# A change to a kernel

A Trainium2 kernel in raw Bass. Each change is traced through the code before it is run; then its result is given, and at the end why.

## The inputs

From the reference program:

~~~python
kernel_name = 'mk_flamingo_gated_d1_seqx_r4_3a1bd9'
~~~

The reference program's inputs, by name, type and shape:

~~~text
x: float32 [16, 256, 256]
ctx_1024: float32 [16, 77, 256]
g_xattn: float32 [1]
g_ffn: float32 [1]
L0_xattn_gamma_media: float32 [256]
L0_xattn_beta_media: float32 [256]
L0_xattn_gamma_lat: float32 [256]
L0_xattn_beta_lat: float32 [256]
L0_xattn_Wq: float32 [256, 1024]
L0_xattn_bq: float32 [1024]
L0_xattn_Wkv: float32 [256, 2048]
L0_xattn_bkv: float32 [2048]
L0_xattn_Wo: float32 [1024, 256]
L0_xattn_bo: float32 [256]
L0_ffn_router_weight: float32 [8, 256]
L0_ffn_correction_bias: float32 [8]
L0_ffn_w_gate: float32 [8, 256, 128]
L0_ffn_w_up: float32 [8, 256, 128]
L0_ffn_w_down: float32 [8, 128, 256]
L0_ffn_sw_gate: float32 [256, 128]
L0_ffn_sw_up: float32 [256, 128]
L0_ffn_sw_down: float32 [128, 256]
~~~

## The kernel

This version passes the check below. Parts that the changes do not touch are left out, as marked.

~~~python
from contextlib import ExitStack
from itertools import islice
import concourse.bass as bass
from concourse import mybir
F32 = mybir.dt.float32
F32R = mybir.dt.float32r
ALU = mybir.AluOpType
ACT = mybir.ActivationFunctionType
AX = mybir.AxisListType
P = 128
EPS = 1e-5
BATCH, TOK, DIM = 16, 256, 256
MEDIA = 77
HEADS, DH = 8, 128
INNER = HEADS * DH
KEYS = TOK + MEDIA
KPAD = KEYS + 1
FC = DIM // P
TT = TOK // P
# ... lines 20 to 22 left out
SCALE = float(DH) ** -0.5
EXP, I = 8, 128
RAW = 3 * FC * INNER + HEADS * DIM
RAW_DMAS = 8
TILES = BATCH * TT
RANKS = 2
SH = 2 * I
GUW = FC * EXP * 2 * I
ROWS = BATCH * TOK
REGION = P + ROWS
HDR = 4
ROW1 = HDR + DIM
PAIR = 2 * ROW1
FAR = 100000
ROUTED = BATCH - 3
# ... lines 38 to 47 left out
def attention(nc, t, x_all, ident, raw, load_ffn, k):
    with ExitStack() as ctx:
        def sb(name, shape, dt=F32):
            return ctx.enter_context(nc.sbuf_tensor(name, shape, dt))
        def ps(name, shape):
            return ctx.enter_context(nc.psum_tensor(name, shape, F32))
        def sem(name):
            return ctx.enter_context(nc.semaphore(name))
# ... lines 56 to 64 left out
        PIECES = ((1, 0), (0, 0), (2, 0), (2, 1), (0, 1), (1, 1), (3, 0), (3, 1))
# ... lines 66 to 92 left out
        ctx_in = sb("ctx_in", [MEDIA, DIM])
# ... lines 94 to 161 left out
        vec_in, media_in = sem("vec_in"), sem("media_in")
# ... lines 163 to 167 left out
        stats_ready, rstd_ready, rstd_step, z_ready = sem("stats_ready"), sem("rstd_ready"), sem("rstd_step"), sem("z_ready")
# ... lines 169 to 182 left out
        ordered, paired = sem("ordered"), sem("paired")
# ... lines 184 to 203 left out
        def _(sp):
# ... lines 205 to 208 left out
            for name, rows in (("gamma_lat", FC), ("beta_lat", FC), ("gamma_media", FC), ("beta_media", FC),
# ... lines 210 to 212 left out
                row += rows
# ... lines 214 to 217 left out
            for n, (which, half) in enumerate(PIECES):
# ... lines 219 to 221 left out
                if n == 2:
                    sp.dma_start(x_all[:, TT:2 * TT, :], x_tiles[:, TT:2 * TT, :]).then_inc(x_in[1], 16)
            sp.wait_ge(z_ready, 3)
            sp.dma_start(ctx_in[:, :], t["ctx_1024"][1]).then_inc(media_in, 16)
            sp.dma_start(x_all[:, 2 * TT:, :], x_tiles[:, 2 * TT:, :]).then_inc(x_in[2], 16)
# ... lines 227 to 239 stand in the diff
                sp.wait_ge(x2lo_ready, b - 2)
                for part, turned in ((0, x2t_hi), (1, x2t_lo)):
                    sp.dma_start(k.turned[part, bass.ds(b - 3, 1), :, :].rearrange("o p n -> (o p) n"), turned[:, :].bitcast(F32)).then_inc(x2t_out, 16)
            sp.wait_ge(x2t_out, 16 * 2 * ROUTED)
            sp.wait_ge(qk_projected, 2 * STEPS)
            for d in range(2):
                for part, w in ((0, k.w_hi), (1, k.w_lo)):
                    sp.dma_start(k.near_slot(w, d).bitcast(F32), k.turned[part, d]).then_inc(k.kept_in[d], 16)
        @block.gpsimd
        def _(pool):
            pool.memset(ident[:, :], 0.0).then_inc(id_ready, 1)
# ... lines 251 to 347 left out
            def step(b, h):
# ... lines 349 to 374 left out
                if h == 4:
                    rows = x_all[:, bass.ds(TT * b, TT), :]
# ... lines 377 to 422 left out
        def _(act):
# ... lines 424 to 436 left out
            def normalise(b, i):
                act.wait_ge(rstd_ready, b + 1)
                _wait(act, tok_turned, FC * b)
                if i < TT:
                    rows = x_all[:, bass.ds(TT * b + i, 1), :].rearrange("p o d -> p (o d)")
                    act.activation(z[:, i, :], rows, ACT.Identity, bias=rs[:, 3, i:i + 1], scale=rs[:, 1, i:i + 1]).then_inc(z_ready, 1)
                else:
                    act.activation(z[0:MEDIA, i, :], ctx_in[:, :], ACT.Identity, bias=rs[0:MEDIA, 3, i:i + 1],
                                   scale=rs[0:MEDIA, 1, i:i + 1]).then_inc(z_ready, 1)
            def turned_tokens(b, c, bank=ps_v):
                act.wait_ge(tok_turned, FC * b + c + 1)
                _wait(act, lnlo_ready, b)
                act.activation(lnf[:, c, 0:TOK], bank[:, 0:TOK], ACT.Identity, bias=gb[:, 1, c:c + 1],
                               scale=gb[:, 0, c:c + 1]).then_inc(tok_scaled, 1)
# ... lines 451 to 904 left out
        def _(pe):
# ... lines 906 to 981 left out
            def route2(b, s):
# ... lines 983 to 986 left out
                for i in range(TT):
                    for c in range(FC):
                        at = c * TOK + i * P
# ... lines 990 to 1080 left out
def sparse_ffn(nc, t, x_all, ident, k):
    with ExitStack() as ctx:
        def sb(name, shape, dt=F32):
            return ctx.enter_context(nc.sbuf_tensor(name, shape, dt))
        def ps(name, shape):
            return ctx.enter_context(nc.psum_tensor(name, shape, F32))
        def sem(name):
            return ctx.enter_context(nc.semaphore(name))
        DUOS = TILES // TT
        LATE = DUOS - ROUTED
        CHUNK = TT * LATE
        LATE0 = TT * ROUTED
        XTILES = TILES + EXP - 3
        XDUOS = RANKS * XTILES // TT
        UNITS = DUOS + XDUOS
# ... lines 1096 to 1107 stand in the diff
        tgf, before, sooner = k.tgf, k.before, k.sooner
        mhalf = sb("mhalf_f", [P, TT])
        eps = sb("eps_f", [P, TT])
        var_e = sb("var_e", [P, TT])
        tri_r, ones_r, base, infos = k.tri_r, k.ones_r, k.base, k.infos
# ... lines 1113 to 1119 stand in the diff
        ht_hi = sb("ht_hi", [P, 2, TOK], F32R)
        ht_lo = sb("ht_lo", [P, 2, TOK], F32R)
# ... lines 1122 to 1139 left out
        thr = sb("thr", [P, ROWS // P])
        tile_no = sb("tile_no", [P, 1])
        part_no = sb("part_no", [P, 1])
        in_half = sb("in_half", [P, 1])
        iota_i = sb("iota_i", [P, 64], mybir.dt.int32)
        n8 = sb("n8", [P, EXP])
        over = k.spare[:, 768:1024].rearrange("p (e n) -> p e n", e=EXP)
        nt = sb("nt", [P, EXP])
        prior = sb("prior", [P, EXP, EXP])
        cum = sb("cum", [P, EXP])
        jin = sb("jin", [P, EXP])
        below = sb("below", [P, EXP])
        mine = sb("mine", [P, EXP])
        natural = sb("natural", [P, EXP])
        first = sb("first", [P, EXP])
        facts = sb("facts", [P, 3, EXP])
        mine_facts = sb("mine_facts", [P, 3, EXP])
        region0 = sb("region0", [P, EXP])
        table = sb("table", [P, 3])
        diag = k.w_hi[:, 3840:3840 + P]
        octal = k.spare[:, 1024:1152].rearrange("p (m n) -> p m n", n=PACK)
        pack_f = sb("pack_f", [P, RANKS * PACKS])
# ... lines 1162 to 1167 stand in the diff
        resid_more = k.spent[:, KEEP * TT * ROW1:(KEEP + 1) * TT * ROW1].rearrange("p (j w) -> p j w", w=ROW1)
        by_rank = (k.d0, k.d1)
        pairs = tuple(region.rearrange("(n k) w -> n (k w)", k=2) for region in by_rank)
# ... lines 1171 to 1173 left out
        ps_h = ps("ps_h", [P, 512])
# ... lines 1175 to 1185 left out
        h_turned, hthi_ready, htlo_ready = sem("f_h_turned"), sem("f_hthi"), sem("f_htlo")
        down_done, resid_ready = sem("f_down"), sem("f_resid")
# ... lines 1188 to 1218 stand in the diff
        def resid_slot(r):
            return resid[:, TT * (r % NR):TT * (r % NR) + TT, :] if r % NR < NR_OWN else resid_more[:, :, :]
        def turned_slot(w, d):
            return kept_slot(w, d) if d < ROUTED else late_slot(w, d - ROUTED)
        def kept_loaded(d):
            if d < 2:
                return kept_in[d], 32
            s, use = (d - 2) % FAR_SLOTS, (d - 2) // FAR_SLOTS + 1
# ... lines 1227 to 1238 stand in the diff
            return sum(waits_for_sum(m) for m in range(n))
        def stash_slot(tile):
# ... lines 1241 to 1246 left out
        def sent_at_once(tile):
            return TT * sum(not waits_for_sum(n) for n in range(tile // TT)) + tile % TT
        def out_slot(tile):
            return divmod(sent_at_once(tile), NY)[::-1]
        def y_uses(y, end):
            return sum(not waits_for_sum(tile // TT) and sent_at_once(tile) % NY == y for tile in range(end))
        block = ctx.enter_context(nc.Block())
        @block.sync
# ... lines 1255 to 1268 stand in the diff
                elif d < 4:
# ... lines 1270 to 1285 stand in the diff
                    sp.wait_ge(sent_late[1], 16 * CHUNK)
                    starts = []
                    for tile in ahead:
                        slot_free(tile)
                        starts.append(start_of(tile))
                        fetch(tile, starts[-1], slice(0, ROW1))
# ... lines 1292 to 1309 stand in the diff
        @block.gpsimd
        def _(pool):
# ... lines 1312 to 1317 left out
            pool.memset(resid[:, :, DIM:], 0.0).then_inc(pads, 1)
            pool.memset(yout[:, :, DIM:], 0.0).then_inc(pads, 1)
            pool.memset(late[:, :, ROW1 + DIM:], 0.0).then_inc(pads, 1)
            pool.iota(row_id[:, :], pattern=[[P, TILES]], base=0, channel_multiplier=1).then_inc(masks, 1)
            pool.iota(iota_i[:, 0:ROWS // P], pattern=[[P, ROWS // P]], base=0, channel_multiplier=0).then_inc(masks, 1)
            pool.iota(iota_i[:, 32:32 + EXP], pattern=[[REGION, EXP]], base=0, channel_multiplier=0).then_inc(masks, 1)
# ... lines 1324 to 1350 left out
            def head_late():
                pool.wait_ge(route, ROUTE)
                pool.wait_ge(late_placed, 1)
                pool.wait_ge(zlate_ready, CHUNK)
                pool.tensor_copy(late[:, :, 0:HDR], infos[:, LATE0:TILES, 0:HDR]).then_inc(late_placed, 1)
                pool.wait_ge(late_placed, 2)
            def send_late(n, tiles):
                region, limit, width = ((pairs[0], EXP * REGION - 1, PAIR), (k.d1[:, :], 2 * EXP * REGION - 1, ROW1))[n]
                for j in tiles:
                    if n == 0:
                        pool.wait_ge(resid_ready, UNIT[ROUTED + j // TT] + 1)
                    pool.indirect_dma_start(region, bass.IndirectOffsetOnAxis(ap=to_late[:, j, n:n + 1], axis=0), late[:, j, 0:width],
                                            None, bounds_check=limit, oob_is_err=False).then_inc(sent_late[n], 16)
            for n in range(EARLY_LO, EARLY):
# ... lines 1365 to 1373 stand in the diff
                region, limit, width = ((k.d1, 2 * EXP * REGION - 1, ROW1), (out, ROWS - 1, DIM))[rank_no]
                pool.wait_ge(e_to, tile + 1)
                pool.wait_ge(e_y, tile + 1)
                if waits_for_sum(tile // TT):
                    rows, gone = stash[:, stash_slot(tile), 0:width], stash_sent
                else:
                    y = out_slot(tile)[0]
                    rows, gone = yout[:, y, 0:width], y_sent[y]
# ... lines 1382 to 1387 stand in the diff
            def normalise_late(j):
                tile = LATE0 + j
                if tile >= TILES - TT:
                    act.wait_ge(shift_ready, 1)
                act.activation(late[:, j, HDR:ROW1], x_all[:, tile, :], ACT.Identity, bias=k.shift[:, tile:tile + 1],
                               scale=k.rstd[:, tile:tile + 1]).then_inc(zlate_ready, 1)
# ... lines 1394 to 1401 left out
            def logit_parts():
                act.wait_ge(late_routed, LATE)
                act.activation(lparts[:, :, :], ps_c[:, 0:CHUNK * 2 * EXP].rearrange("p (i n) -> p i n", i=CHUNK),
                               ACT.Copy).then_inc(late_logits, 1)
            def logit_gate():
                act.wait_ge(late_logits, 2)
                act.activation(tl[:, :, :], logits[:, :, :], ACT.Tanh, scale=0.5).then_inc(late_logits, 1)
# ... lines 1409 to 1414 left out
            def hidden_hi(n):
                act.wait_ge(h_turned, n + 1)
                if n >= 2:
# ... lines 1418 to 1424 stand in the diff
                act.wait_ge(x_turned, LATE + n + 1)
                act.wait_ge(gu_done, DUOS + n - 1)
                act.activation(k.near_slot(k.w_hi, n % 2), ps_x[:, (LATE + n) % 2, :], ACT.Copy).then_inc(xthi_ready, 1)
            def e_address(n):
# ... lines 1429 to 1438 stand in the diff
                if n == KEPT_FROM[1]:
                    act.wait_ge(stash_sent, 16 * TT * KEEP)
                for i in range(TT):
# ... lines 1442 to 1448 stand in the diff
                    normalised(g + 1)
                if 0 <= g + 1 - DUOS < XDUOS and g >= DUOS:
                    e_tokens_hi(g + 1 - DUOS)
                if g < UNITS:
                    gate(g)
# ... lines 1454 to 1460 stand in the diff
                    e_stash(g - 2 - DUOS)
                if g < LATE:
# ... lines 1463 to 1469 left out
                if g in DOWN_AT:
                    split_hi(DOWN_AT[g])
        @block.vector
        def _(dve):
# ... lines 1474 to 1492 left out
            def residual(g):
                d = ORDER[g]
                dve.wait_ge(down_done, g + 1)
                if d < ROUTED:
# ... lines 1497 to 1503 left out
                    rows = resid_slot(r)[:, :, 0:DIM]
                else:
                    rows = late[:, TT * (d - ROUTED):TT * (d - ROUTED) + TT, ROW1:ROW1 + DIM]
# ... lines 1507 to 1519 left out
            def routing():
# ... lines 1521 to 1597 left out
                def r_place():
                    dve.wait_ge(counted, 1)
                    dve.wait_ge(route, r0 + 23)
                    dve.tensor_tensor(place[:, :, :, :], ps_c[:, 0:CHUNK * SLOT].rearrange("p (i k e) -> p i k e", i=CHUNK, k=RANKS),
                                      base[:, :].rearrange("p (k e) -> p k e", k=RANKS).unsqueeze(1)
                                      .to_broadcast([P, CHUNK, RANKS, EXP]), ALU.add).then_inc(route, 1)
                    dve.wait_ge(route, r0 + 24)
                    dve.tensor_tensor(base[:, :], ps_c[:, CHUNK * SLOT:(CHUNK + 1) * SLOT], base[:, :], ALU.add).then_inc(route, 1)
# ... lines 1606 to 1608 left out
                def r_dest():
                    dve.wait_ge(route, r0 + 26)
                    dve.tensor_reduce(info[:, :, 4:6], place[:, :, :, :], AX.X, ALU.add).then_inc(route, 1)
                def r_dest_int():
                    dve.wait_ge(route, r0 + 27)
                    dve.tensor_copy(to_late[:, :, 0], info[:, :, 4]).then_inc(route, 1)
                    dve.tensor_scalar(info[:, :, 3], info[:, :, 5], 2.0, 1.0, ALU.mult, ALU.add).then_inc(route, 1)
# ... lines 1616 to 1621 stand in the diff
                        part = slice(n * HALF, (n + 1) * HALF)
                        dve.wait_ge(route, ROUTE)
# ... lines 1624 to 1678 stand in the diff
                dve.wait_ge(octal_set, PACK + 2)
                dve.tensor_copy(pack_r[:, :], pack_f[:, :]).then_inc(octal_set, 1)
            dve.tensor_scalar(to_r[:, 0:LATE0], infos[:, 0:LATE0, 4], 2.0, 1.0, ALU.mult, ALU.add).then_inc(to_r_ready, 1)
# ... lines 1682 to 1685 left out
            def e_tokens_lo(n):
                dve.wait_ge(xthi_ready, LATE + n + 1)
                dve.tensor_tensor(k.near_slot(k.w_lo, n % 2), ps_x[:, (LATE + n) % 2, :], k.near_slot(k.w_hi, n % 2).bitcast(F32),
                                  ALU.subtract).then_inc(xtlo_ready, 1)
            def e_output(n):
# ... lines 1691 to 1711 stand in the diff
                    e_tokens_lo(g + 1 - DUOS)
                for _ in range(a):
                    pending.pop(0)()
                if g < UNITS:
                    hidden(g)
                for _ in range(b):
                    pending.pop(0)()
# ... lines 1719 to 1722 left out
                for _ in range(c):
                    pending.pop(0)()
                if 0 <= g - 1 < DUOS:
                    residual(g - 1)
                if g - 2 >= DUOS:
# ... lines 1728 to 1733 stand in the diff
                    e_tokens_lo(0)
                if g in DOWN_AT:
                    split_lo(DOWN_AT[g])
        @block.tensor
        def _(pe):
            def turn_late(j):
# ... lines 1740 to 1742 left out
                for c in range(FC):
                    for i in range(TT):
                        mm = pe.transpose(ps_x[:, j % 2, c * TOK + i * P:c * TOK + (i + 1) * P],
                                          late[:, TT * j + i, HDR + c * P:HDR + (c + 1) * P], ident[:, :])
                mm.then_inc(x_turned, 1)
            def route_late(j):
                pe.wait_ge(xtlo_ready, j + 1)
                for i in range(TT):
                    for c in range(FC):
                        at = c * TOK + i * P
# ... lines 1753 to 1775 left out
            def shared_down(g):
                pe.wait_ge(h_done, g + 1)
                if g >= 2:
                    pe.wait_ge(resid_ready, g - 1)
                for i in range(TT):
                    mm = pe.matmul(ps_o[:, g % 2, i * DIM:(i + 1) * DIM], by_rows(g)[:, i * P:(i + 1) * P], sd[:, :],
                                   start=True, stop=True)
                mm.then_inc(down_done, 1)
            def count():
# ... lines 1785 to 1788 left out
                for i in range(CHUNK):
                    mm = pe.matmul(ps_c[:, (i + 1) * SLOT:(CHUNK + 1) * SLOT], ones_r[:, :],
# ... lines 1791 to 1796 stand in the diff
                pe.wait_ge(octal_set, PACK + 3)
                pe.matmul(ps_c[:, 0:P], ones_r[:, :], diag[:, :], start=True, stop=True)
                pe.transpose(ps_c[0:1, 256:256 + P], table[:, 0:1], ident[:, :])
                pe.matmul(ps_c[0:1, 256 + P:256 + P + RANKS * PACKS], which_r[:, :], pack_r[:, :], start=True, stop=True)\
# ... lines 1801 to 1815 stand in the diff
                pe.wait_ge(xtlo_ready, LATE + n + 1)
                pe.wait_ge(h_done, DUOS + n - 1)
                x_hi, x_lo = k.near_slot(k.w_hi, n % 2), k.near_slot(k.w_lo, n % 2)
                for i in range(TT):
                    e = which[i]
                    m = 0
                    for c in range(FC):
                        at = c * TOK + i * P
                        for x, w in ((x_hi, gu_hi), (x_hi, gu_lo), (x_lo, gu_hi)):
                            mm = pe.matmul(ps_g[:, n % 2, i * TOK:(i + 1) * TOK], x[:, at:at + P],
                                           w[:, c, bass.ds(e, 1), :].rearrange("p o n -> p (o n)"), start=m == 0, stop=m == 3 * FC - 1)
# ... lines 1827 to 1849 left out
            for g in range(UNITS + 2):
# ... lines 1851 to 1855 left out
                if 0 <= n < XDUOS:
                    known[n] = []
                    for tile in range(TT * n, TT * n + TT):
                        rank_no, j = divmod(tile, XTILES)
# ... lines 1860 to 1876 left out
                if 0 <= g - 1 < LATE:
# ... lines 1878 to 1888 stand in the diff
    for k_no, name in enumerate(("sw_gate", "sw_up")):
# ... lines 1890 to 1892 left out
    for c in range(FC):
        rows = slice(c * P, (c + 1) * P)
        for k_no, name in enumerate(("w_gate", "w_up")):
            engine.dma_start(raw_gu[:, c, :, k_no * I:(k_no + 1) * I],
                             t["L0_ffn_" + name][:, rows, :].rearrange("e p i -> p e i")).then_inc(k.raw_in, 16)
    engine.dma_start(raw_dn[:, :, :], t["L0_ffn_w_down"].rearrange("e p d -> p e d")).then_inc(k.raw_in, 16)
def build(nc, t):
    with ExitStack() as ctx:
        def sb(name, shape, dt=F32):
            return ctx.enter_context(nc.sbuf_tensor(name, shape, dt))
        x_all = sb("x_all", [P, TILES, DIM])
        ident = sb("ident", [P, P])
# ... lines 1905 to 1909 left out
        k.before = sb("before", [P, EXP, EXP])
# ... lines 1911 to 1916 left out
        k.base0 = sb("base0", [P, SLOT])
        k.base = sb("base", [P, SLOT])
# ... lines 1919 to 1924 left out
        k.near_slot = lambda w, s: w[:, INNER * 2 + s * TT * DIM:INNER * 2 + (s + 1) * TT * DIM]
# ... lines 1926 to 1928 left out
        def weights(kind, part):
            if part == "raw":
                at = {"gu": 0, "sh": GUW, "dn": GUW + FC * SH, "sd": GUW + FC * SH + EXP * DIM}[kind]
# ... lines 1932 to 1935 left out
            else:
# ... lines 1937 to 1939 left out
                at = {"sh": 3 * INNER, "sd": 3 * INNER + FC * SH, "dn": 6 * INNER}[kind]
# ... lines 1941 to 1973 left out
~~~

## The check

Each version is built for the chip and then run in the instruction-level simulator with its race detector on. The run must end, and the outputs must be finite and agree with the reference within bounds. A version can fail by a data race, a semaphore race, a deadlock, NaN or inf, wrong values, a read of memory that it has not written, or a refusal by the build. The simulator fills memory that was never written with NaN and refuses most reads of bytes that still belong to an earlier tile. The race detector takes semaphore waits and drains, with what follows from them, as order. Queue order serves between TensorE's matmuls and transposes, except in the row-tile case below; on another engine it does not order a compute instruction's write after an earlier compute instruction's read, whatever the distance. It also counts as data races, when nothing orders them, two engines on one PSUM bank and 32-partition quadrant, reads included; two matmuls from different row tiles of one tiling mode into one bank and quadrant; and two Pool instructions in which different Q7 cores both read or both write the same 16 partitions, the cores being counted from each operand's start partition. A wait on an engine's compute instruction covers its earlier compute instructions. Most reads of SBUF or PSUM bytes last written under another tensor's name are refused, padding included.

## Change 1, to the kernel above

~~~diff
--- before.py
+++ after.py
@@ -227,13 +227,13 @@
             sp.wait_ge(wlo_ready, len(DVE_LO))
             sp.wait_ge(wlo_pool, len(POOL_LO))
             load_ffn(sp)
+            sp.wait_ge(z_ready, 3 * 2)
+            sp.dma_start(ctx_in[:, :], t["ctx_1024"][2]).then_inc(media_in, 16)
             sp.wait_ge(empty_ready, 2)
             for region in (k.d0, k.d1):
                 pairs = region.rearrange("(n k) w -> n k w", k=2)
                 for e in range(EXP):
                     sp.dma_start(pairs[e * REGION:e * REGION + P, :, :], rowz[:, :, :]).then_inc(empty_out, 16)
-            sp.wait_ge(z_ready, 3 * 2)
-            sp.dma_start(ctx_in[:, :], t["ctx_1024"][2]).then_inc(media_in, 16)
             with sp.Fori(3, BATCH) as b:
                 sp.wait_ge(z_ready, 3 * b)
                 sp.dma_start(ctx_in[:, :], t["ctx_1024"][bass.ds(b, 1)].rearrange("o j d -> (o j) d")).then_inc(media_in, 16)
@@ -1096,12 +1096,15 @@
         HALF = P // RANKS
         PACK = 8
         PACKS = HALF // PACK
-        NB, NY, NR, NR_OWN = 16, 7, 6, 5
+        NB, NX, NY, NR, NR_OWN = 28, 16, 7, 6, 5
+        NU = NB // TT
+        SPLIT = (16, 21)
         KEEP = 4
         KEPT_FROM = (0, XTILES // TT)
         OUT_AT = {2: (0, 1), 3: (2, 3, 4, 5), 4: (6, 7, 8, 9),
                   18: (36,), 20: (37, 38), 21: (39, 40, 41, 42), 22: (43, 44, 45)}
         FAR_SLOTS = 3
+        FIRST = SPLIT[0]
         gu_hi, gu_lo, dn_hi, dn_lo = k.weights("gu", "hi"), k.weights("gu", "lo"), k.weights("dn", "hi"), k.weights("dn", "lo")
         sh_hi, sh_lo, sd = k.weights("sh", "hi"), k.weights("sh", "lo"), k.weights("sd", "raw")
         bias_half = sb("bias_half", [P, EXP])
@@ -1113,7 +1116,8 @@
         row_id = sb("row_id", [P, TILES], mybir.dt.int32)
         late = sb("late", [P, CHUNK, PAIR])
         resid = sb("resid", [P, NR_OWN * TT, ROW1])
-        xin = sb("xin", [P, NB, PAIR])
+        xin = sb("xin", [P, NX, PAIR])
+        xin_more = x_all[:, 0:LATE0, :].rearrange("p t d -> p (t d)")[:, 0:(NB - NX) * PAIR].rearrange("p (s w) -> p s w", w=PAIR)
         yout = sb("yout", [P, NY, ROW1])
         silu = sb("silu", [P, TT, I])
         act_h = sb("act_h", [P, 2, TT, I])
@@ -1162,6 +1166,20 @@
         pack_r = sb("pack_r", [P, RANKS * PACKS], F32R)
         which_r = sb("which_r", [P, 1], F32R)
         tab_row = sb("tab_row", [1, P + RANKS * PACKS], mybir.dt.int32)
+        first_half = sb("first_half", [P, 1])
+        nfull = sb("nfull", [P, EXP])
+        tfull = sb("tfull", [P, EXP])
+        cfull = sb("cfull", [P, EXP])
+        jfull = sb("jfull", [P, EXP])
+        room = sb("room", [P, EXP])
+        bfull = sb("bfull", [P, EXP])
+        sfull = sb("sfull", [P, EXP])
+        gone = sb("gone", [P, EXP])
+        past = sb("past", [P, EXP])
+        own_full = sb("own_full", [P, 2, EXP])
+        table_full = sb("table_full", [P, 2])
+        which_full = sb("which_full", [P, 1], F32R)
+        tab_full = sb("tab_full", [1, RANKS * PACKS + P], mybir.dt.int32)
         skip = k.spare[:, 1152:1280]
         to_row = sb("to_row", [P, RANKS * XTILES], mybir.dt.int32)
         stash = k.spent[:, 0:KEEP * TT * ROW1].rearrange("p (j w) -> p j w", w=ROW1)
@@ -1188,31 +1206,31 @@
         sent = [sem(f"f_sent{n}") for n in range(NR)]
         sent_late = [sem(f"f_sent_late{n}") for n in range(RANKS)]
         octal_set = sem("f_octal")
+        full = sem("f_full")
         tab, facts_ready, turned_tab, tab_ready, skip_ready = sem("f_tab"), sem("f_facts"), sem("f_turned_tab"), sem("f_tab_ready"), sem("f_skip")
         kept_in = k.kept_in
-        row_in = [sem(f"x_row_in{s}") for s in range(NB)]
+        row_in = [sem(f"x_row_in{u}") for u in range(NU)]
         y_sent = [sem(f"x_y_sent{s}") for s in range(NY)]
         e_y, e_to = sem("x_y"), sem("x_to")
         stashed, stash_sent = sem("x_stashed"), sem("x_stash_sent")
         ROUTE = 30
-        ORDER = list(range(6)) + list(range(ROUTED, DUOS)) + list(range(6, ROUTED))
+        ORDER = list(range(DUOS))
         UNIT = {d: g for g, d in enumerate(ORDER)}
         SENT = [d for d in ORDER if d < ROUTED]
-        DOWN = (3, 0, 1, 2)
-        DOWN_AT = {8: 0, 13: 1, 14: 2, 15: 3}
-        LATE_AFTER = 5
-        READ_AHEAD = 6
-        SUMS_THEN_ROWS = ((8, 2), (4, 4), (4, 4))
+        DOWN = (2, 0, 1, 3)
+        DOWN_AT = {12: 0, 13: 1, 14: 2, 16: 3}
+        FULL_AT, FULL_READ_AT = 4, 4
+        FULL_MADE, FULL_TURNED, FULL_READ = 18, 19, 20
         COUNT_AT, TABLE_AT, READ_AT = 7, 11, 12
-        STEPS_AT = {4: (1, 0, 0), 5: (2, 2, 2), 6: (2, 2, 2), 7: (2, 2, 1), 8: (2, 2, 2), 9: (2, 2, 2), 10: (2, 2, 0)}
+        STEPS_AT = {1: (0, 0, 3), 2: (1, 1, 2), 3: (1, 1, 2), 4: (1, 0, 0), 5: (2, 2, 2), 6: (2, 2, 2), 7: (2, 2, 1), 8: (2, 2, 2), 9: (2, 2, 2), 10: (2, 2, 1)}
         def down_weights(n, part):
             return k.weights("dn", part)[:, 2 * DOWN[n]:2 * DOWN[n] + 2, :]
         silu_flat = silu[:, :, :].rearrange("p i n -> p (i n)")
         def by_rows(g):
             return act_h[:, g % 2, :, :].rearrange("p i n -> p (i n)")
         def kept_slot(w, d):
-            if d < 2 or d >= ROUTED - 2:
-                return k.near_slot(w, d if d < 2 else d - (ROUTED - 2))
+            if d < 2:
+                return k.near_slot(w, d)
             return k.far_slot(w, (d - 2) % FAR_SLOTS)
         def late_slot(w, j):
             return k.near_slot(w, j) if j < 2 else k.far_slot(w, FAR_SLOTS)
@@ -1227,12 +1245,18 @@
             return kept_in[s], 32 * (use + (s < 2))
         def uses(tile, ring):
             return tile // ring + 1
+        def xin_slot(tile):
+            at = tile % NB
+            return xin[:, at, :] if at < NX else xin_more[:, at - NX, :]
         def split_fetch(tile):
-            return tile % XTILES < NB
-        def fetches(tile):
-            return sum(1 + split_fetch(n) for n in range(tile % NB, tile, NB)) + 1
-        def fetches_with_sum(tile):
-            return fetches(tile) + split_fetch(tile)
+            return tile % XTILES < SPLIT[tile // XTILES]
+        def sums_apart(n):
+            return sum(split_fetch(TT * n + i) for i in range(TT))
+        def fetched(n):
+            return sum(TT + sums_apart(m) for m in range(n % NU, n, NU)) + TT
+        def fetched_with_sum(tile):
+            n = tile // TT
+            return fetched(n) + sums_apart(n) if split_fetch(tile) else fetched(n)
         def waits_for_sum(n):
             return any(first <= n < first + KEEP for first in KEPT_FROM)
         def stash_no(n):
@@ -1255,14 +1279,16 @@
         def _(sp):
             def start_of(tile):
                 rank_no, j = divmod(tile, XTILES)
+                if tile < FIRST:
+                    at = RANKS * PACKS + tile
+                    return sp.value_load(tab_full[0:1, at:at + 1], min_val=0, max_val=EXP * REGION - P)
                 return sp.value_load(tab_row[0:1, rank_no * HALF + j:rank_no * HALF + j + 1], min_val=0, max_val=EXP * REGION - P)
             def slot_free(tile):
                 if tile >= NB:
                     sp.wait_ge(e_y, tile - NB + 1)
                     sp.wait_ge(e_to, tile - NB + 1)
             def fetch(tile, start, columns):
-                s = tile % NB
-                sp.dma_start(xin[:, s, columns], pairs[tile // XTILES][bass.ds(start, P), columns]).then_inc(row_in[s], 16)
+                sp.dma_start(xin_slot(tile)[:, columns], pairs[tile // XTILES][bass.ds(start, P), columns]).then_inc(row_in[tile // TT % NU], 16)
             for d in range(2, ROUTED):
                 if d >= 2 + FAR_SLOTS:
                     sp.wait_ge(gu_done, UNIT[d - FAR_SLOTS] + 1)
@@ -1270,16 +1296,14 @@
                     sp.wait_ge(kept_in[d - 2], 32)
                 for part, w in ((0, k.w_hi), (1, k.w_lo)):
                     sp.dma_start(kept_slot(w, d).bitcast(F32), k.turned[part, d]).then_inc(kept_in[(d - 2) % FAR_SLOTS], 16)
-            sp.wait_ge(tab_ready, 1)
+            sp.wait_ge(full, FULL_READ)
             for rank_no in range(RANKS):
-                ahead = range(rank_no * XTILES, rank_no * XTILES + NB)
+                ahead = range(rank_no * XTILES, rank_no * XTILES + SPLIT[rank_no])
                 if rank_no == 0:
-                    starts = [start_of(tile) for tile in ahead[:READ_AHEAD]]
-                    sp.wait_ge(sent_late[0], 16 * CHUNK)
-                    for n, tile in enumerate(ahead):
-                        if n >= READ_AHEAD:
-                            starts.append(start_of(tile))
-                        fetch(tile, starts[n], slice(0, ROW1))
+                    starts = []
+                    for tile in ahead:
+                        starts.append(start_of(tile))
+                        fetch(tile, starts[-1], slice(0, ROW1))
                     for n in range(NR):
                         sp.wait_ge(sent[n], 16 * TT * len(range(n, ROUTED, NR)))
                 else:
@@ -1292,18 +1316,16 @@
                     for y in range(NY):
                         sp.wait_ge(y_sent[y], 16 * y_uses(y, XTILES))
                     sp.wait_ge(stash_sent, 16 * (TT * KEEP + 1))
-                sums, whole = iter(zip(ahead, starts)), iter(range(rank_no * XTILES + NB, (rank_no + 1) * XTILES))
-                def fetch_whole(tile):
+                for tile, start in zip(ahead, starts):
+                    sp.wait_ge(row_in[tile // TT % NU], 16 * fetched(tile // TT))
+                    fetch(tile, start, slice(ROW1, PAIR))
+                for tile in range(rank_no * XTILES + SPLIT[rank_no], (rank_no + 1) * XTILES):
+                    if tile == FIRST:
+                        sp.wait_ge(tab_ready, 1)
+                        sp.wait_ge(sent_late[0], 16 * CHUNK)
+                        sp.wait_ge(resid_ready, ROUTED)
                     slot_free(tile)
                     fetch(tile, start_of(tile), slice(0, PAIR))
-                for n_sums, n_whole in SUMS_THEN_ROWS:
-                    for tile, start in islice(sums, n_sums):
-                        sp.wait_ge(row_in[tile % NB], 16 * fetches(tile))
-                        fetch(tile, start, slice(ROW1, PAIR))
-                    for tile in islice(whole, n_whole):
-                        fetch_whole(tile)
-                for tile in whole:
-                    fetch_whole(tile)
             for y in range(NY):
                 sp.wait_ge(y_sent[y], 16 * y_uses(y, RANKS * XTILES))
             sp.wait_ge(stash_sent, 16 * RANKS * TT * KEEP)
@@ -1365,9 +1387,8 @@
                 split_lo(n)
             for r in range(ROUTED):
                 send(r)
-                if r == LATE_AFTER:
-                    head_late()
-                    send_late(0, range(CHUNK))
+            head_late()
+            send_late(0, range(CHUNK))
             send_late(1, range(CHUNK))
             def send_row(tile):
                 rank_no = tile // XTILES
@@ -1382,6 +1403,8 @@
                 pool.indirect_dma_start(region[:, :], bass.IndirectOffsetOnAxis(ap=to_row[:, tile:tile + 1], axis=0), rows,
                                         None, bounds_check=limit, oob_is_err=False).then_inc(gone, 16)
             for tile in range(RANKS * XTILES):
+                if tile == XTILES:
+                    pool.drain()
                 send_row(tile)
         @block.scalar
         def _(act):
@@ -1418,7 +1441,7 @@
                     act.wait_ge(down_done, DUOS + n - 1)
                 act.activation(ht_hi[:, n % 2, :], ps_h[:, 0:TOK], ACT.Copy).then_inc(hthi_ready, 1)
             def split_hi(n):
-                last_in_slot = UNIT[DUOS - 1] if n == 0 else UNIT[ROUTED - 6 + n]
+                last_in_slot = UNIT[(ROUTED - 3, ROUTED - 2, ROUTED - 1, DUOS - 1)[n]]
                 act.wait_ge(gu_done, last_in_slot + 1)
                 act.activation(down_weights(n, "hi"), down_weights(n, "raw"), ACT.Copy).then_inc(whi_ready, 1)
             def e_tokens_hi(n):
@@ -1429,10 +1452,12 @@
                 for i in range(TT):
                     tile = TT * n + i
                     rank_no, j = divmod(tile, XTILES)
-                    s = tile % NB
-                    act.wait_ge(row_in[s], 16 * fetches(tile))
+                    act.wait_ge(row_in[n % NU], 16 * fetched(n))
                     col = rank_no * HALF + j
-                    act.activation(to_row[:, tile:tile + 1], xin[:, s, 3 - rank_no:4 - rank_no], ACT.Identity,
+                    if tile < FIRST:
+                        act.activation(to_row[:, tile:tile + 1], xin_slot(tile)[:, 3 - rank_no:4 - rank_no], ACT.Copy).then_inc(e_to, 1)
+                        continue
+                    act.activation(to_row[:, tile:tile + 1], xin_slot(tile)[:, 3 - rank_no:4 - rank_no], ACT.Identity,
                                    bias=skip[:, col:col + 1]).then_inc(e_to, 1)
             def e_stash(n):
                 act.wait_ge(down_done, DUOS + n + 1)
@@ -1442,7 +1467,7 @@
                     tile = TT * n + i
                     rank_no = tile // XTILES
                     act.activation(stash[:, stash_slot(tile), 0:DIM], ps_o[:, n % 2, i * DIM:(i + 1) * DIM], ACT.Copy,
-                                   scale=xin[:, tile % NB, rank_no:rank_no + 1]).then_inc(stashed, 1)
+                                   scale=xin_slot(tile)[:, rank_no:rank_no + 1]).then_inc(stashed, 1)
             normalised(0)
             for g in range(UNITS + 1):
                 if g + 1 < LATE:
@@ -1454,7 +1479,7 @@
                 if g > DUOS:
                     hidden_hi(g - 1 - DUOS)
                 if g > DUOS:
-                    if g == DUOS + 1:
+                    if g == DUOS + 1 + FIRST // TT:
                         act.wait_ge(skip_ready, 1)
                     e_address(g - 1 - DUOS)
                 if g - 2 >= DUOS and waits_for_sum(g - 2 - DUOS):
@@ -1616,6 +1641,56 @@
                     dve.tensor_scalar(to_late[:, :, 1], info[:, :, 5], 2.0, None, ALU.mult).then_inc(route, 1)
                 return [r_logits, r_choices, r_pairs, r_groups, r_pick, r_mask, r_compare, r_ties, r_ranks, r_selected, r_partner, r_order, r_chosen, r_scores,
                         r_select, r_sum, r_invert, r_weights, r_place, r_own_place, r_dest, r_dest_int]
+            def full_steps():
+                def f_numbers():
+                    dve.wait_ge(tab, 4)
+                    dve.scalar_tensor_tensor(out=nfull[:, :], in0=base[:, 0:EXP], scalar=0.5 - P, in1=k.base0[:, 0:EXP], op0=ALU.add,
+                                             op1=ALU.subtract).then_inc(full, 1)
+                def f_over():
+                    dve.wait_ge(full, 1)
+                    dve.tensor_tensor(over[:, :, :], nfull[:, :].unsqueeze(2).to_broadcast([P, EXP, ROWS // P]),
+                                      thr[:, :].unsqueeze(1).to_broadcast([P, EXP, ROWS // P]), ALU.is_gt).then_inc(full, 1)
+                def f_tiles():
+                    dve.wait_ge(full, 2)
+                    dve.tensor_reduce(tfull[:, :], over[:, :, :], AX.X, ALU.add).then_inc(full, 1)
+                def f_prior():
+                    dve.wait_ge(full, 3)
+                    dve.tensor_tensor(prior[:, :, :], tfull[:, :].unsqueeze(1).to_broadcast([P, EXP, EXP]), before[:, :, :],
+                                      ALU.mult).then_inc(full, 1)
+                def f_cum():
+                    dve.wait_ge(full, 4)
+                    dve.tensor_reduce(cfull[:, :], prior[:, :, :], AX.X, ALU.add).then_inc(full, 1)
+                def f_jin():
+                    dve.wait_ge(full, 5)
+                    dve.tensor_scalar(jfull[:, :], cfull[:, :], -1.0, part_no[:, 0:1], ALU.mult, ALU.add).then_inc(full, 1)
+                    dve.tensor_scalar(room[:, :], cfull[:, :], -1.0, float(FIRST), ALU.mult, ALU.add).then_inc(full, 1)
+                def f_below():
+                    dve.wait_ge(full, 7)
+                    dve.tensor_tensor(bfull[:, :], jfull[:, :], tfull[:, :], ALU.is_lt).then_inc(full, 1)
+                    dve.tensor_scalar(sfull[:, :], jfull[:, :], float(P), float(P), ALU.mult, ALU.add).then_inc(full, 1)
+                    dve.tensor_tensor(gone[:, :], room[:, :], tfull[:, :], ALU.min).then_inc(full, 1)
+                def f_mine():
+                    dve.wait_ge(full, 10)
+                    dve.scalar_tensor_tensor(out=bfull[:, :], in0=jfull[:, :], scalar=0.0, in1=bfull[:, :], op0=ALU.is_ge,
+                                             op1=ALU.mult).then_inc(full, 1)
+                    dve.tensor_tensor(sfull[:, :], sfull[:, :], region0[:, :], ALU.add).then_inc(full, 1)
+                    dve.wait_ge(tab, 5)
+                    dve.tensor_scalar(gone[:, :], gone[:, :], 0.0, first_half[:, 0:1], ALU.max, ALU.mult).then_inc(full, 1)
+                def f_own():
+                    dve.wait_ge(full, 13)
+                    dve.tensor_tensor(own_full[:, 0, :], sfull[:, :], bfull[:, :], ALU.mult).then_inc(full, 1)
+                    dve.tensor_tensor(own_full[:, 1, :], facts[:, 1, :], bfull[:, :], ALU.mult).then_inc(full, 1)
+                    dve.tensor_scalar(past[:, :], gone[:, :], float(P), float(P), ALU.mult, ALU.add).then_inc(full, 1)
+                def f_table():
+                    dve.wait_ge(full, 16)
+                    dve.tensor_reduce(table_full[:, :], own_full[:, :, :], AX.X, ALU.add).then_inc(full, 1)
+                def f_which():
+                    dve.wait_ge(full, 17)
+                    dve.tensor_copy(which_full[:, :], table_full[:, 1:2]).then_inc(full, 1)
+                return [f_numbers, f_over, f_tiles, f_prior, f_cum, f_jin, f_below, f_mine, f_own, f_table, f_which]
+            def read_full():
+                dve.wait_ge(full, FULL_TURNED)
+                dve.tensor_copy(tab_full[:, :], ps_h[0:1, 0:RANKS * PACKS + P]).then_inc(full, 1)
             def table_steps():
                 def t_numbers():
                     for n in range(RANKS):
@@ -1624,55 +1699,61 @@
                         dve.tensor_tensor(n8[part, :], base[part, n * EXP:(n + 1) * EXP], k.base0[part, n * EXP:(n + 1) * EXP],
                                           ALU.subtract).then_inc(tab, 1)
                 def t_over():
-                    dve.wait_ge(tab, 6 + 2)
+                    dve.wait_ge(tab, 7 + 2)
                     dve.tensor_tensor(over[:, :, :], n8[:, :].unsqueeze(2).to_broadcast([P, EXP, ROWS // P]),
                                       thr[:, :].unsqueeze(1).to_broadcast([P, EXP, ROWS // P]), ALU.is_gt).then_inc(tab, 1)
                 def t_tiles():
-                    dve.wait_ge(tab, 6 + 3)
+                    dve.wait_ge(tab, 7 + 3)
                     dve.tensor_reduce(nt[:, :], over[:, :, :], AX.X, ALU.add).then_inc(tab, 1)
+                def t_left():
+                    dve.wait_ge(tab, 7 + 4)
+                    dve.tensor_tensor(nt[:, :], nt[:, :], gone[:, :], ALU.subtract).then_inc(tab, 1)
                 def t_prior():
-                    dve.wait_ge(tab, 6 + 4)
+                    dve.wait_ge(tab, 7 + 5)
                     dve.tensor_tensor(prior[:, :, :], nt[:, :].unsqueeze(1).to_broadcast([P, EXP, EXP]), before[:, :, :],
                                       ALU.mult).then_inc(tab, 1)
                 def t_cum():
-                    dve.wait_ge(tab, 6 + 5)
+                    dve.wait_ge(tab, 7 + 6)
                     dve.tensor_reduce(cum[:, :], prior[:, :, :], AX.X, ALU.add).then_inc(tab, 1)
                 def t_jin():
-                    dve.wait_ge(tab, 6 + 6)
+                    dve.wait_ge(tab, 7 + 7)
                     dve.tensor_scalar(jin[:, :], cum[:, :], -1.0, tile_no[:, 0:1], ALU.mult, ALU.add).then_inc(tab, 1)
                 def t_below():
-                    dve.wait_ge(tab, 6 + 7)
+                    dve.wait_ge(tab, 7 + 8)
                     dve.tensor_tensor(below[:, :], jin[:, :], nt[:, :], ALU.is_lt).then_inc(tab, 1)
-                    dve.tensor_scalar(natural[:, :], jin[:, :], float(P), float(P), ALU.mult, ALU.add).then_inc(tab, 1)
+                    dve.scalar_tensor_tensor(out=natural[:, :], in0=jin[:, :], scalar=float(P), in1=past[:, :], op0=ALU.mult,
+                                             op1=ALU.add).then_inc(tab, 1)
                 def t_mine():
-                    dve.wait_ge(tab, 6 + 9)
+                    dve.wait_ge(tab, 7 + 10)
                     dve.scalar_tensor_tensor(out=mine[:, :], in0=jin[:, :], scalar=0.0, in1=below[:, :], op0=ALU.is_ge,
                                              op1=ALU.mult).then_inc(tab, 1)
                     dve.tensor_tensor(first[:, :], natural[:, :], n8[:, :], ALU.min).then_inc(tab, 1)
                 def t_facts():
-                    dve.wait_ge(tab, 6 + 11)
+                    dve.wait_ge(tab, 7 + 12)
                     dve.tensor_tensor(facts[:, 0, :], first[:, :], region0[:, :], ALU.add).then_inc(tab, 1)
                     dve.tensor_tensor(facts[:, 2, :], natural[:, :], first[:, :], ALU.subtract).then_inc(tab, 1)
                 def t_own():
-                    dve.wait_ge(tab, 6 + 13)
+                    dve.wait_ge(tab, 7 + 14)
                     dve.tensor_tensor(mine_facts[:, :, :], facts[:, :, :], mine[:, :].unsqueeze(1).to_broadcast([P, 3, EXP]),
                                       ALU.mult).then_inc(tab, 1)
                 def t_table():
-                    dve.wait_ge(tab, 6 + 14)
+                    dve.wait_ge(tab, 7 + 15)
                     dve.tensor_reduce(table[:, :], mine_facts[:, :, :], AX.X, ALU.add).then_inc(facts_ready, 1)
                 def t_rows():
                     dve.wait_ge(facts_ready, 1)
                     dve.tensor_scalar(diag[:, :], ident[:, :], table[:, 2:3], None, ALU.mult).then_inc(facts_ready, 1)
                     dve.tensor_copy(which_r[:, :], table[:, 1:2]).then_inc(facts_ready, 1)
-                return [t_numbers, t_over, t_tiles, t_prior, t_cum, t_jin, t_below, t_mine, t_facts, t_own, t_table, t_rows]
+                return [t_numbers, t_over, t_tiles, t_left, t_prior, t_cum, t_jin, t_below, t_mine, t_facts, t_own, t_table, t_rows]
             def read_table():
                 dve.wait_ge(turned_tab, 1)
                 dve.tensor_copy(tab_row[:, :], ps_c[0:1, 256:256 + P + RANKS * PACKS]).then_inc(tab_ready, 1)
                 dve.tensor_scalar(skip[:, :], ps_c[:, 0:P], part_no[:, 0:1], float(FAR), ALU.is_gt, ALU.mult).then_inc(skip_ready, 1)
             def constants():
                 dve.wait_ge(tab, 4)
-                dve.tensor_scalar(in_half[:, :], part_no[:, :], HALF - 0.5, float(-HALF), ALU.is_gt, ALU.mult).then_inc(tab, 1)
+                dve.tensor_scalar(first_half[:, :], part_no[:, :], HALF - 0.5, None, ALU.is_lt).then_inc(tab, 1)
                 dve.wait_ge(tab, 5)
+                dve.tensor_scalar(in_half[:, :], first_half[:, :], float(HALF - FIRST), float(-HALF), ALU.mult, ALU.add).then_inc(tab, 1)
+                dve.wait_ge(tab, 6)
                 dve.tensor_tensor(tile_no[:, :], part_no[:, :], in_half[:, :], ALU.add).then_inc(tab, 1)
                 dve.wait_ge(octal_set, PACK + 1)
                 dve.tensor_reduce(pack_f[:, :], octal[:, :, :], AX.X, ALU.add).then_inc(octal_set, 1)
@@ -1691,21 +1772,20 @@
                 for tile in tiles_out(n):
                     m, i = divmod(tile, TT)
                     rank_no = tile // XTILES
-                    s = tile % NB
-                    dve.wait_ge(row_in[s], 16 * fetches_with_sum(tile))
+                    dve.wait_ge(row_in[m % NU], 16 * fetched_with_sum(tile))
                     if waits_for_sum(m):
                         rows = stash[:, stash_slot(tile), 0:DIM]
                         dve.wait_ge(stashed, TT * stash_no(m) + i + 1)
-                        dve.tensor_tensor(rows, rows, xin[:, s, ROW1:ROW1 + DIM], ALU.add).then_inc(e_y, 1)
+                        dve.tensor_tensor(rows, rows, xin_slot(tile)[:, ROW1:ROW1 + DIM], ALU.add).then_inc(e_y, 1)
                         continue
                     y, before_it = out_slot(tile)
                     dve.wait_ge(down_done, DUOS + m + 1)
                     if before_it:
                         dve.wait_ge(y_sent[y], 16 * before_it)
                     dve.scalar_tensor_tensor(out=yout[:, y, 0:DIM], in0=ps_o[:, n % 2, i * DIM:(i + 1) * DIM],
-                                             scalar=xin[:, s, rank_no:rank_no + 1], in1=xin[:, s, ROW1:ROW1 + DIM],
+                                             scalar=xin_slot(tile)[:, rank_no:rank_no + 1], in1=xin_slot(tile)[:, ROW1:ROW1 + DIM],
                                              op0=ALU.mult, op1=ALU.add).then_inc(e_y, 1)
-            pending = routing() + table_steps()
+            pending = full_steps() + routing() + table_steps()
             for g in range(UNITS + 2):
                 a, b, c = STEPS_AT.get(g, (0, 0, 0))
                 if g >= DUOS and g + 1 < UNITS:
@@ -1728,6 +1808,8 @@
                     e_output(g - 2 - DUOS)
                 if g == 1:
                     constants()
+                if g == FULL_READ_AT:
+                    read_full()
                 if g == READ_AT:
                     read_table()
                 if g + 1 == DUOS:
@@ -1791,6 +1873,11 @@
                                    flat[:, i:i + 1, :].to_broadcast([P, CHUNK - i, SLOT]), start=False, stop=i == CHUNK - 1,
                                    skip_group_check=True)
                 mm.then_inc(counted, 1)
+            def turn_full():
+                pe.wait_ge(full, FULL_MADE)
+                pe.wait_ge(octal_set, PACK + 3)
+                pe.matmul(ps_h[0:1, 0:RANKS * PACKS], which_full[:, :], pack_r[:, :], start=True, stop=True)
+                pe.transpose(ps_h[0:1, RANKS * PACKS:RANKS * PACKS + P], table_full[:, 0:1], ident[:, :]).then_inc(full, 1)
             def turn_table():
                 pe.wait_ge(route, 25)
                 pe.wait_ge(facts_ready, 3)
@@ -1801,15 +1888,17 @@
                   .then_inc(turned_tab, 1)
             def e_turn_tokens(n):
                 pe.wait_ge(xtlo_ready, LATE + n - 1)
-                for i in range(TT):
-                    tile = TT * n + i
-                    pe.wait_ge(row_in[tile % NB], 16 * fetches(tile))
+                pe.wait_ge(row_in[n % NU], 16 * fetched(n))
                 for c in range(FC):
                     for i in range(TT):
                         mm = pe.transpose(ps_x[:, (LATE + n) % 2, c * TOK + i * P:c * TOK + (i + 1) * P],
-                                          xin[:, (TT * n + i) % NB, HDR + c * P:HDR + (c + 1) * P], ident[:, :])
+                                          xin_slot(TT * n + i)[:, HDR + c * P:HDR + (c + 1) * P], ident[:, :])
                 mm.then_inc(x_turned, 1)
             def experts_of(pack):
+                if pack < FIRST // PACK:
+                    return pe.value_load(tab_full[0:1, pack:pack + 1], min_val=0, max_val=EXP ** PACK - 1)
+                if pack == FIRST // PACK:
+                    pe.wait_ge(tab_ready, 1)
                 at = P + pack
                 return pe.value_load(tab_row[0:1, at:at + 1], min_val=0, max_val=EXP ** PACK - 1)
             def e_gate_up(n, which):
@@ -1878,11 +1967,12 @@
                     route_late(g - 1)
                 if g == COUNT_AT:
                     count()
+                if g == FULL_AT:
+                    turn_full()
                 if g == TABLE_AT:
                     turn_table()
                 if n == -1:
-                    pe.wait_ge(tab_ready, 1)
-                    pe.wait_ge(skip_ready, 1)
+                    pe.wait_ge(full, FULL_READ)
                     e_turn_tokens(0)
 def load_ffn_weights(engine, t, k):
     raw_gu, raw_dn, raw_sd, raw_sh = (k.weights(kind, "raw") for kind in ("gu", "dn", "sd", "sh"))
~~~

### Trace

1. Hunks in order.
- Attention SP: the `ctx_1024[2]` load moves ahead of the `empty_out` DMAs.
- Constants: `NB=28, NX=16, NU=14`, `SPLIT=(16,21)`, `FIRST=16`. The ring is `xin` (16 slots) plus `xin_more`, a view of `x_all`.
- New small tensors, `tab_full`, semaphore `full`. `row_in` is now per duo (14 instead of 16).
- `ORDER` becomes natural; `DOWN`, `DOWN_AT`, `STEPS_AT`, `kept_slot` change.
- SP: early fetches wait `full` 20 and read `tab_full`; tile 16 waits `tab_ready`, `sent_late[0]`, `resid_ready`.
- Pool: late sends follow all routed sends; a drain is added at tile 37.
- ACT: `split_hi` limits, `e_address` with Copy for the first 16 tiles.
- DVE: `full_steps`, `read_full`, `t_left`, `tab` counts 6 to 7.
- PE: `turn_full` into `ps_h`, duo waits, `experts_of`, and the `skip_ready` wait removed.

2. Context load. `wait_ge(z_ready, 6)` still guards `ctx_in` and still precedes the Fori's `z_ready` 9. Could the empties now come too late? They need `empty_ready` 2 and follow batch 1's normalise. A cycle would need batch 1's normalise to wait for `empty_out`; the printed `normalise` waits `rstd_ready` and `tok_turned` only. The Pool side is left out.

3. `full` counts. f_numbers 1, f_over 2, f_tiles 3, f_prior 4, f_cum 5, f_jin 6 and 7, f_below 8 to 10, f_mine 11 to 13, f_own 14 to 16, f_table 17, f_which 18. The waits 1, 2, 3, 4, 5, 7, 10, 13, 16, 17 match. PE waits 18 and gives 19, `read_full` waits 19 and gives 20. No rival increment can meet any of these.

4. `tab` counts. Pool gives 4. `constants` gives 5, 6, 7 with waits 4, 5, 6. t_numbers gives 8 and 9; t_over waits 9; t_tiles 10; t_left 11; t_prior 12; t_cum 13; t_jin 14; t_below 15, giving 16 and 17; t_mine 17, giving 18 and 19; t_facts 19, giving 20 and 21; t_own 21; t_table 22. All agree.

5. Step schedule. Steps: 11 + 22 + 13 = 46. `STEPS_AT`: 3+4+4+1+6+6+5+6+6+5 = 46. At g=1 the three steps run before `constants()`. Does one need `tab` 5 there? f_mine does, and it is popped at g=3, after `constants` at g=1. Routing starts at g=4 as before. The table ends at g=10, before `TABLE_AT` 11.

6. Reuse of `over` and `prior`, and the write of `base`. f_numbers reads `base` at g=1; r_place writes it at g=8. DVE has waited `full` 17 in between, which covers the read. `over` is rewritten by t_over after f_tiles' read was covered by `full` 3. Spare columns 768:1024 are now written at g=1; no printed view overlaps them (octal begins at 1024, skip at 1152).

7. Arithmetic. `nfull = n - 127.5`; comparing with multiples of 128 gives floor(n/128), if `thr` holds those multiples (its fill is left out). Early rows: 26*128 = 3328 over 8 experts. The sum of floors is at least (3328 - 8*127)/128, over 18, so 16 full tiles always exist. `gone = clamp(16 - cfull, 0, tfull)`, zeroed in the second half. `in_half`: 48-64 = -16 for the first half, -64 for the second. Tile 16 gets number 0; partitions 0..15 are negative and drop out by `is_ge`. `natural = jin*128 + gone*128 + 128` continues after the removed tiles. The rest fits 37-16 = 21 slots exactly when the former total fitted 37.

8. `turn_full`. `which_full` is F32R like `pack_r`; output columns 0:16, then the transpose to 16:144, one bank, nothing accumulating. The `tab_full` shape [1,144] matches; start index `16 + tile`, pack index `pack` agree. Is `ps_h` in use at g=4? Its other users are the expert hidden transposes and their readers, after g=16, and PE waits `full` 20 at n=-1 before them, so DVE's read is ordered. PE at g=4 waits for DVE's g=3 steps; DVE's `read_full` ends g=4 after PE's down. No cycle shows.

9. Does an early DRAM read meet a late write? The first 16 fetches no longer wait `sent_late[0]`. They read rows j*128+128 to j*128+255 with j below the early full count. `send_late(0)` places late rows past the early count, so the bytes differ. Residual scatters write the odd half; the first fetch reads 0:ROW1, and the sums follow `sent[n]` waits. Tile 16 onwards may contain late rows and waits `sent_late[0]`. Completion of attention's own row sends lies in left-out lines.

10. `xin_more`. 12*520 = 6240 elements, below 26*256 = 6656, so the late rows 26..31 of `x_all` are untouched. Tiles 16..27 write it first. Earlier readers are residuals of d<13; `ORDER` is natural and `resid_ready` 13 covers exactly those. `normalise_late` reads tiles 26 up. The bytes stay under the name `x_all`, and each slot is filled 0:PAIR.

11. `row_in` per duo. Duo 0: firsts 32, sums 64. Duo 7 the same. Duo 14 (tiles 28, 29): `fetched` = 4+2 = 6, value 96; its slots waited e_y 1 and 2, whose outputs waited 64. Duo 18 (tiles 36, 37), u=4: 6, then the sum of 37 makes 7. Tile 36's output waits 96, which needs tile 37's first fetch. Could that deadlock with SP's `y_sent` wait? SP issues tiles 37..57 before it, and `slot_free(57)` needs e_y 30 and e_to 30 only. Tile 37's sum is issued only after SP sees 96, so it cannot fill the earlier wait. The last, duo 36 (tiles 72, 73), u=8: duo 8 gives 2, duo 22 (44, 45) gives 4, plus 2 makes 8. Good.

12. Token slots. Far slots: d=10 last in 2, d=11 in 0, d=12 in 1, late d=15 in 3. `DOWN=(2,0,1,3)` with limits (10, 11, 12, 15) matches, provided far slot s is down chunk s (layout left out). Near slots keep d=13, 14; `e_tokens_hi(0)` waits `gu_done` 15, covering both. The d≥5 loads wait the reader of d-3, always the same far slot.

13. Addresses. Tiles under 16 hold no overlap rows, so Copy without skip suffices. `skip_ready` is waited at g=25, where n=8 and tile 16 begins. PE's pack 2 waits `tab_ready`. PE's lost `skip_ready` wait guarded `ps_c`, which no printed expert step writes; `h_done` later covers that DVE read anyway. The local `gone` in `send_row` shadows the tensor harmlessly.

14. Pool order. Late sends wait `resid_ready` up to 16, which needs no routed expert output; SP's `sent[n]` waits need only earlier sends. No cycle. Space: about 1 to 1.5 KiB more, total not formable. SP now holds up to 21 loaded starts instead of 16; the Trainium skill does not say how many registers there are.

15. Weighing. Nothing certain was found. The riskiest new access is the fetch into `xin_more` over `x_all`, closed by `sp.wait_ge(resid_ready, ROUTED)`; next is the early read of `d0`, closed by the full-tile arithmetic. The residual risk is register or SBUF space and unseen lines. The forecast is a pass.

Verdict before the run: it passes the check (chance of passing: 77 in 100).

### Result

The version failed with a semaphore race.

~~~text
SemaphoreRace: SP (I-8839) increments semaphore 234:x_row_in4 from 112 to 128 and is not ordered after DVE (I-10655)'s wait for it >= 112, which can be met by SP (I-8607) (incremented it to 112) and also by this update: on hardware the wait may pass after either.
~~~

## Trying a fix

`x_row_in4` serves duos 4, 18 and 32. Duo 4 brings 64. In duo 18, tile 36 comes whole and tile 37 in two parts: 96 for the first fetches, 112 with the sum. DVE's wait for 112 is tile 37's in `e_output`; SP's update to 112 is that sum and its update to 128 is tile 64's fetch. `slot_free(64)` waits `e_y` 37, tile 36's output, which needed 96 only. So the later fetch is ordered after neither DVE's 112 wait nor the sum. The change to `row_in[tile // TT % NU]` made the count span two tiles while slots stayed single. A repair must hold a duo's first fetch until both earlier outputs are done. `slot_free` serves every reuse; only duo 18 is mixed.

~~~diff
--- before.py
+++ after.py
@@ -1286,5 +1286,5 @@
             def slot_free(tile):
                 if tile >= NB:
-                    sp.wait_ge(e_y, tile - NB + 1)
+                    sp.wait_ge(e_y, tile // TT * TT + TT - NB)
                     sp.wait_ge(e_to, tile - NB + 1)
             def fetch(tile, start, columns):
~~~

Tile 64 now waits `e_y` 38, which follows DVE's wait for 112. Even tiles wait one output more, the count that their odd partner already waited, and no expert duo starts before both its tiles arrive; tile 37's sum is issued well before tile 64, so no cycle appears. Odd tiles, space and semaphore counts stay unchanged. The remaining risk is a second fault hidden behind this one, perhaps in left-out lines. Chance of passing: 80 in 100.

The patched version passed the check.

The run confirms that holding tile 64 for `e_y` 38 closes the race and that no second fault stood behind it; the patched version was not run on a chip. The patch cures the fault. It orders more than the fault needs: every even tile that reuses a slot waits for one output more, and the duos other than 18 did not need that. The try's "A repair must hold" is too strong, since it is enough that tile 64's fetch is ordered after DVE's wait for 112 or after the increment of tile 37's sum. That `e_y` 37 and 38 are the outputs of tiles 36 and 37 rests on `tiles_out`, whose lines are left out; Pool's `pool.wait_ge(e_y, tile + 1)` agrees with that order. `e_to` may keep its old count, since both address waits of a duo ask for one value.

## Why change 1 failed

The rule is the checker's: an increment that a wait did not count is safe when ordered after that wait, or after the increments that it counted. Where both outputs of a duo wait for one value, the first output proves it reached.

Before the change, `row_in[s]` belonged to one slot, so `slot_free` waited for the output whose own wait had read that semaphore.

The Trainium skill's page "DMA: Bandwidth & Descriptors" gives the same hazard for two DMAs in flight on one semaphore: partial increments can fill the count. A chip could thus add sum columns of tile 37 that had not landed.

The trace in hindsight. Step 11 went wrong. It found duo 18 mixed: "Tile 36's output waits 96", "the sum of 37 makes 7". It then compared that sum only with the earlier 96 wait, and checked `slot_free(57)` only for deadlock. The next users of u=4, tiles 64 and 65, were never followed; the step jumped to duo 36. "Good" rested on matching totals, with the assumption that the slot wait still protected the semaphore.

Step 3 asked about rival increments for `full`; the same question was not put to the 112 wait on `row_in`. Step 15's "Nothing certain was found" inherits the gap, and naming the `xin_more` fetch as the riskiest access pointed elsewhere.

To carry over. When per-slot DMA semaphores are merged into one per group, check that the first fetch of the group's next use is ordered, for each wait on the previous use, after that wait or after the increments that it counted, above all in a group whose members wait for different values.
